# A change to a kernel

A Trainium2 kernel in Tile for eight cores. Each change is traced through the code before it is run; then its result is given, and at the end why.

## The inputs

From the reference program:

~~~python
kernel_name = 'mk_xattn_ffn_d1_seqx_r4_1f0990'
~~~

The reference program's inputs, by name, type and shape, before any split over the cores:

~~~text
x: bfloat16 [16, 256, 512]
ctx_2048: bfloat16 [16, 256, 512]
L0_xattn_Wq: bfloat16 [512, 512]
L0_xattn_bq: bfloat16 [512]
L0_xattn_Wk: bfloat16 [512, 512]
L0_xattn_bk: bfloat16 [512]
L0_xattn_Wv: bfloat16 [512, 512]
L0_xattn_bv: bfloat16 [512]
L0_xattn_Wo: bfloat16 [512, 512]
L0_xattn_bo: bfloat16 [512]
L0_ffn_gate_weight: bfloat16 [8, 512]
L0_ffn_gate_up_weights: bfloat16 [8, 704, 512]
L0_ffn_down_weights: bfloat16 [8, 512, 352]
L0_ffn_shared_gate_up: bfloat16 [1408, 512]
L0_ffn_shared_down: bfloat16 [512, 704]
~~~

## The kernel

This version passes the check below.

~~~python
import concourse.bass as bass
import concourse.tile as tile
from concourse import mybir
from concourse.libnrt import ArmIdentity, get_dma_mask_from_physical
from concourse.masks import make_identity
BF = mybir.dt.bfloat16
F32 = mybir.dt.float32
U32 = mybir.dt.uint32
ALU = mybir.AluOpType
ACTF = mybir.ActivationFunctionType
AX = mybir.AxisListType
R8 = ("core_a", "core_b", "hbm")
GROUPS = [list(range(8))]
NEG = -1.0e30
CAP = 128
NS = 8 * CAP
def input_shard_spec():
    return {
        "x": (R8, None, None),
        "ctx_2048": (R8, None, None),
        "L0_ffn_gate_up_weights": (R8, None, None),
        "L0_ffn_down_weights": (R8, None, None),
        "L0_ffn_shared_gate_up": (R8, None),
        "L0_ffn_shared_down": (R8, None),
    }
def kernel(tc, ins, outs):
    nc = tc.nc
    out = outs[0]
    D = 512
    x_d = ins["x"][:, :, :].rearrange("a s d -> (a s) d").rearrange("(t p) d -> p t d", p=128)
    c_d = ins["ctx_2048"][:, :, :].rearrange("a s d -> (a s) d").rearrange("(t p) d -> p t d", p=128)
    xs = [nc.dram_tensor("xs_scratch%d" % b, [NS, D], BF) for b in range(2)]
    ys = [nc.dram_tensor("ys_scratch%d" % b, [NS, D], BF) for b in range(2)]
    from contextlib import ExitStack
    with ExitStack() as es:
        const = es.enter_context(tc.sbuf_pool(name="const", bufs=1))
        wts = es.enter_context(tc.sbuf_pool(name="wts", bufs=1))
        sml = es.enter_context(tc.sbuf_pool(name="sml", bufs=2))
        psp = es.enter_context(tc.psum_pool(name="ps", bufs=2))
        work_cm = tc.sbuf_pool(name="work", bufs=2)
        work = work_cm.__enter__()
        early_cm = tc.sbuf_pool(name="early", bufs=1)
        early = early_cm.__enter__()
        big_cm = tc.psum_pool(name="psbig", bufs=1)
        bigp = big_cm.__enter__()
        ones = const.tile([128, 128], BF, name="ones")
        nc.vector.memset(ones[:], 1.0)
        ident = const.tile([128, 128], BF, name="ident")
        make_identity(nc, ident[:])
        ctx_sb = wts.tile([128, 4, D], BF, name="ctx_sb", tag="cx")
        x_sb = wts.tile([128, 4, D], BF, name="x_sb", tag="xx")
        wn = {n: early.tile([128, 4, D], BF, name="wn_" + n, tag="wn", bufs=3) for n in "kqvo"}
        dn_w = early.tile([128, 4, D], BF, name="dn_n", tag="wn", bufs=3)
        dn_n = dn_w[:].rearrange("p a b -> p (a b)")[:, 0:4 * 352].rearrange("p (c f) -> p c f", c=4)
        wsrc = {n: ins["L0_xattn_W" + n][:, :].rearrange("(c p) d -> p c d", p=128) for n in "kvqo"}
        gu_n = wts.tile([128, 6, D], BF, name="gu_n", tag="gs")
        sgu_n = early.tile([128, 2, D], BF, name="sgu_n")
        sd_n = early.tile([64, 704], BF, name="sd_n")
        gw_n = early.tile([8, D], BF, name="gw_n")
        brow = early.tile([128, 3, D], BF, name="brow")
        bo_bc = early.tile([128, D], BF, name="bo_bc")
        nc.vector.memset(brow[:], 0.0)
        sgu_src = ins["L0_ffn_shared_gate_up"]
        gu_src = ins["L0_ffn_gate_up_weights"]
        nc.sync.dma_start(out=ctx_sb[:, 0:2], in_=c_d[:, 0:2])
        nc.scalar.dma_start(out=wn["k"][:], in_=wsrc["k"])
        nc.sync.dma_start(out=x_sb[:, 0:2], in_=x_d[:, 0:2])
        nc.scalar.dma_start(out=wn["q"][:], in_=wsrc["q"])
        for i, n in enumerate("kvq"):
            nc.sync.dma_start(out=brow[0:1, i, :], in_=ins["L0_xattn_b" + n][:].rearrange("(o d) -> o d", o=1))
        nc.sync.dma_start(out=wn["v"][:], in_=wsrc["v"])
        nc.sync.dma_start(out=ctx_sb[:, 2:4], in_=c_d[:, 2:4])
        nc.sync.dma_start(out=x_sb[:, 2:4], in_=x_d[:, 2:4])
        nc.sync.dma_start(out=sgu_n[:, 0, :], in_=sgu_src[0:128, :])
        nc.sync.dma_start(out=sgu_n[0:48, 1, :], in_=sgu_src[128:176, :])
        nc.sync.dma_start(out=gu_n[:, 0:5, :], in_=gu_src[0, 0:640, :].rearrange("(c p) d -> p c d", p=128))
        nc.sync.dma_start(out=gu_n[0:64, 5, :], in_=gu_src[0, 640:704, :])
        nc.sync.dma_start(out=bo_bc[:], in_=ins["L0_xattn_bo"][:].rearrange("(o d) -> o d", o=1).to_broadcast([128, D]))
        nc.sync.dma_start(out=sd_n[:], in_=ins["L0_ffn_shared_down"][:, :])
        nc.sync.dma_start(out=gw_n[:], in_=ins["L0_ffn_gate_weight"][:, :])
        nc.sync.dma_start(out=wn["o"][:], in_=wsrc["o"])
        nc.sync.dma_start(out=dn_n, in_=ins["L0_ffn_down_weights"][0, :, :].rearrange("(c p) f -> p c f", p=128))
        mhalf = const.tile([128, 2], F32, name="mhalf")
        nc.vector.memset(mhalf[:], -0.5)
        sel = const.tile([128, 4, 2, 16], BF, name="sel")
        nc.vector.memset(sel[:], 0.0)
        nc.gpsimd.affine_select(out=sel[:], in_=sel[:], pattern=[[0, 4], [-1, 2], [0, 16]],
                                compare_op=ALU.not_equal, fill=1.0, base=0, channel_multiplier=1)
        mneg = const.tile([128, 8, 2, 16], BF, name="mneg")
        nc.vector.memset(mneg[:], NEG)
        nc.gpsimd.affine_select(out=mneg[:], in_=mneg[:], pattern=[[0, 8], [-1, 2], [0, 16]],
                                compare_op=ALU.not_equal, fill=0.0, base=0, channel_multiplier=1)
        nident = const.tile([128, 128], BF, name="nident")
        nc.vector.tensor_scalar(out=nident[:], in0=ident[:], scalar1=-1.0, scalar2=None, op0=ALU.mult)
        zrow = early.tile([128, D], BF, name="zrow")
        nc.vector.memset(zrow[:], 0.0)
        econst = const.tile([128, 2, 8], F32, name="econst")
        nc.vector.memset(econst[:], 2.718281828459045)
        upper = const.tile([128, 128], BF, name="upper")
        iota8 = const.tile([128, 8], F32, name="iota8")
        ebase = const.tile([128, 8], F32, name="ebase")
        def late_consts():
            nc.gpsimd.affine_select(out=upper[:], in_=ones[:], pattern=[[1, 128]],
                                    compare_op=ALU.is_gt, fill=0.0, base=0, channel_multiplier=-1)
            nc.gpsimd.iota(iota128[:], pattern=[[1, 128]], base=0, channel_multiplier=0, allow_small_or_imprecise_dtypes=True)
            nc.gpsimd.iota(iota8[:], pattern=[[1, 8]], base=0, channel_multiplier=0, allow_small_or_imprecise_dtypes=True)
            nc.gpsimd.iota(ebase[:], pattern=[[CAP, 8]], base=0, channel_multiplier=0, allow_small_or_imprecise_dtypes=True)
        flip = [0]
        def evac(o, i):
            flip[0] ^= 1
            if flip[0]:
                nc.vector.tensor_copy(o, i)
            else:
                nc.scalar.copy(o, i)
        def ln_stats(src, nm, power=True):
            st = sml.tile([128, 2, 6], F32, name="st" + nm)
            mv = sml.tile([128, 2, 2], F32, name="mv" + nm)
            rs = sml.tile([128, 2], F32, name="rs" + nm)
            for t in range(2):
                nc.vector.bn_stats(st[:, t], src[:, t])
            for t in range(2):
                nc.vector.bn_aggr(mv[:, t], st[:, t])
            nc.vector.tensor_scalar(out=rs[:], in0=mv[:, :, 1], scalar1=1e-5, scalar2=None, op0=ALU.add)
            if power:
                ln_pow(rs)
            return mv, rs
        def ln_pow(rs):
            nc.gpsimd.tensor_tensor(out=rs[:], in0=rs[:], in1=mhalf[:], op=ALU.pow)
        def ln_norm(dst, src, mr):
            mv, rs = mr
            for t in range(2):
                nc.vector.tensor_scalar(out=dst[:, t], in0=src[:, t], scalar1=mv[:, t, 0:1], scalar2=rs[:, t:t + 1],
                                        op0=ALU.subtract, op1=ALU.mult)
        def tok_T(src, dst, b):
            tp = psp.tile([128, 4, 2, 128], BF, name="tp", tag="tp")
            for t in range(2):
                for c in range(4):
                    nc.tensor.transpose(tp[:, c, t, :], src[:, t, c * 128:(c + 1) * 128], ident[:])
            return tp
        def w_T(src, dst, act=False):
            for c2 in range(2):
                tp = psp.tile([128, 2, 4, 128], BF, name="tp", tag="tp")
                for c in range(2):
                    for r in range(4):
                        nc.tensor.transpose(tp[:, c, r, :], src[:, r, (c2 * 2 + c) * 128:(c2 * 2 + c + 1) * 128], ident[:])
                (nc.vector.tensor_copy if act is None or (c2 and not act) else nc.scalar.copy)(dst[:, c2 * 2:c2 * 2 + 2, :], tp[:].rearrange("p c r k -> p c (r k)"))
        ctxT = early.tile([128, 4, D], BF, name="ctxT")
        xn = early.tile([128, 4, D], BF, name="xn", tag="xn")
        xnT = early.tile([128, 4, D], BF, name="xnT", tag="xnT")
        ctxV = {b: early.tile([128, 4, 256], BF, name="ctxV", tag="ctxV", bufs=2) for b in range(2)}
        guT = early.tile([128, 4, 704], BF, name="guT")
        sguT = early.tile([128, 4, 176], BF, name="sguT")
        KT = early.tile([128, 4, D], BF, name="KT")
        QT = early.tile([128, 4, D], BF, name="QT")
        V2 = early.tile([128, 4, D], BF, name="V2")
        wT = {n: early.tile([128, 4, D], BF, name="wT_" + n, tag="wT", bufs=3) for n in "kqvo"}
        x1 = wts.tile([128, 4, D], F32, name="x1")
        def project(n, lhs, bias_idx):
            p = psp.tile([128, D], F32, name="mm", tag="mm")
            for c in range(4):
                nc.tensor.matmul(p[:], lhsT=lhs(c), rhs=wT[n][:, c, :], start=(c == 0), stop=(c == 3 and bias_idx is None))
            if bias_idx is not None:
                nc.tensor.matmul(p[:], lhsT=ones[:], rhs=brow[:, bias_idx, :], start=False, stop=True)
            return p
        def do_K(t):
            p = project("k", lambda c: ctxT[:, c, t * 128:(t + 1) * 128], 0)
            s = work.tile([128, D], BF, name="k_sb", tag="pj", bufs=3)
            nc.scalar.copy(s[:], p[:])
            nc.vector.transpose(KT[:, t, :].rearrange("p (q h) -> p h q", h=16), s[:])
        def do_Q(t):
            p = project("q", lambda c: xnT[:, c, t * 128:(t + 1) * 128], 2)
            s = work.tile([128, D], BF, name="q_sb", tag="pj", bufs=3)
            nc.scalar.copy(s[:], p[:])
            nc.vector.transpose(QT[:, t, :].rearrange("p (q h) -> p h q", h=16), s[:])
        def do_V(t):
            return do_V2(t, do_V1(t))
        def do_V1(t):
            p = project("v", lambda c: ctxV[t // 2][:, c, (t % 2) * 128:(t % 2 + 1) * 128], 1)
            s = work.tile([128, D], BF, name="v_sb", tag="vsb", bufs=2)
            nc.scalar.copy(s[:], p[:])
            return s
        def do_V2(t, s):
            do_V2b(t, do_V2a(s))
        def do_V2a(s):
            vt = work.tile([128, D], BF, name="vt", tag="pj", bufs=3)
            nc.vector.transpose(vt[:], s[:])
            return vt
        def do_V2b(t, vt):
            nc.vector.transpose(V2[:, t, :], vt[:].rearrange("p (g b s) -> p b s g", g=16, s=2))
        def ctx_T(b):
            tp = tok_T(ctx_sb[:, 2 * b:2 * b + 2], None, b)
            nc.vector.tensor_copy(ctxT[:, :, b * 256:(b + 1) * 256], tp[:].rearrange("p c t k -> p c (t k)"))
            for t in range(2):
                nc.scalar.copy(ctxV[b][:, :, t * 128:(t + 1) * 128].rearrange("p c (g j e) -> p c g j e", j=4, g=4),
                               tp[:, :, t, :].rearrange("p c (j g e) -> p c g j e", j=4, g=4))
        def xn_T(b):
            tp = tok_T(xn[:, 2 * b:2 * b + 2], None, b)
            nc.scalar.copy(xnT[:, :, b * 256:(b + 1) * 256], tp[:].rearrange("p c t k -> p c (t k)"))
        S = bigp.tile([128, 4, 2, 256], F32, name="big", tag="big", bufs=1)
        def scores(b):
            for j in range(4):
                nc.tensor.matmul(S[:, j, b, :], lhsT=sel[:].rearrange("p c s h -> p (c s h)"),
                                 rhs=mneg[:].rearrange("p b s g -> p (b s g)"), start=True, stop=False, skip_group_check=True)
            for tt in range(2):
                t = b * 2 + tt
                for i in range(4):
                    for c in range(4):
                        for j in range(4):
                            o = (8 * c + 2 * i) * 16
                            nc.tensor.matmul(S[32 * c:32 * c + 32, j, b, tt * 128 + i * 32: tt * 128 + i * 32 + 32],
                                             lhsT=QT[32 * j:32 * j + 32, t, o:o + 32], rhs=KT[32 * j:32 * j + 32, t, o:o + 32],
                                             start=False, stop=True, skip_group_check=True,
                                             tile_position=(32 * j, 32 * c))
        def softmax_a(b):
            Sv = S[:, :, b, :].rearrange("p j (b k) -> p j b k", k=32)
            mx = sml.tile([128, 4, 8], BF, name="mx")
            nc.vector.tensor_reduce(out=mx[:], in_=Sv, axis=AX.X, op=ALU.max)
            return mx
        def softmax_a2(b, mx):
            Sv = S[:, :, b, :].rearrange("p j (b k) -> p j b k", k=32)
            for j in range(4):
                nc.tensor.matmul(S[:, j, b, :].rearrange("p (b k) -> p b k", k=32), lhsT=nident[:],
                                 rhs=mx[:, j, :].unsqueeze(2).to_broadcast([128, 8, 32]), start=False, stop=True, skip_group_check=True)
            ex = work.tile([128, 4, 8, 32], BF, name="ex", bufs=1)
            nc.scalar.activation(ex[:], Sv, ACTF.Exp)
            return ex
        def softmax_b(ex):
            sm = sml.tile([128, 4, 8], F32, name="sm")
            nc.vector.tensor_reduce(out=sm[:], in_=ex[:], axis=AX.X, op=ALU.add)
            nc.vector.reciprocal(sm[:], sm[:])
            return sm
        def softmax_b2(ex, sm):
            nc.vector.tensor_tensor(out=ex[:], in0=ex[:], in1=sm[:].unsqueeze(3).to_broadcast([128, 4, 8, 32]), op=ALU.mult)
        def softmax_c(ex):
            wt_ = work.tile([128, 4, 8, 32], BF, name="wgtT", bufs=1)
            nc.vector.transpose(wt_[:].rearrange("p j b k -> p (j b k)"), ex[:].rearrange("p j b k -> p (j b k)"))
            return wt_
        def av(b, wt_):
            for tt in range(2):
                t = b * 2 + tt
                v2 = V2[:, t, :].rearrange("p (b d) -> p b d", d=32)
                for i in range(4):
                    for j in range(4):
                        for c in range(4):
                            ov = S[32 * j:32 * j + 32, c, b, tt * 128:(tt + 1) * 128].rearrange("p (h e) -> p e h", h=16)
                            nc.tensor.matmul(ov[:, 2 * i:2 * i + 2, :],
                                             lhsT=v2[32 * c:32 * c + 32, j * 4 + i, :],
                                             rhs=wt_[32 * c:32 * c + 32, j, tt * 4 + i, :],
                                             start=True, stop=True, skip_group_check=True,
                                             tile_position=(32 * c, 32 * j))
            osb = work.tile([128, 2, 16, 4, 8], BF, name="osb", bufs=1)
            at = work.tile([128, 2, D], BF, name="at", bufs=1)
            for tt in range(2):
                nc.scalar.copy(osb[:, tt].rearrange("p h c e -> p c h e"),
                                   S[:, :, b, tt * 128:(tt + 1) * 128].rearrange("p c (h e) -> p c h e", h=16))
                nc.vector.transpose(at[:, tt], osb[:, tt].rearrange("p h c e -> p (h c e)"))
            return at
        def at_T(b, at):
            tp = psp.tile([128, 4, 2, 128], BF, name="tp", tag="tp")
            for t in range(2):
                for c in range(4):
                    nc.tensor.transpose(tp[:, c, t, :], at[:, t, c * 128:(c + 1) * 128], ident[:])
            atT = work.tile([128, 4, 2, 128], BF, name="atT", bufs=1)
            nc.scalar.copy(atT[:], tp[:])
            return atT
        def o_proj(b, atT):
            for t in range(2):
                p = project("o", lambda c: atT[:, c, t, :], None)
                nc.vector.tensor_tensor(out=x1[:, 2 * b + t, :], in0=p[:], in1=x1[:, 2 * b + t, :], op=ALU.add)
            return ln_stats(x1[:, 2 * b:2 * b + 2, :], "b", power=(b == 0))
        def o_norm(b, mr):
            ln_norm(h2[:, 2 * b:2 * b + 2, :], x1[:, 2 * b:2 * b + 2, :], mr)
        def h2_T(b):
            tp = psp.tile([128, 4, 2, 128], BF, name="tp", tag="tp")
            for t in range(2):
                for c in range(4):
                    nc.tensor.transpose(tp[:, c, t, :], h2[:, 2 * b + t, c * 128:(c + 1) * 128], ident[:])
            nc.vector.tensor_copy(h2T[:, :, b * 256:(b + 1) * 256], tp[:].rearrange("p c t k -> p c (t k)"))
        dnT = wts.tile([128, 3, D], BF, name="dnT")
        sdT = wts.tile([128, 6, 64], BF, name="sdT")
        nc.vector.memset(dnT[0:32, 2, :], 0.0)
        nc.vector.memset(sdT[0:64, 5, :], 0.0)
        gwT = wts.tile([128, 4, 8], BF, name="gwT")
        a_gu = wts.tile([128, 8, 4 * 704], BF, name="a_gu")
        a_dn = wts.tile([128, 8, 3 * D], BF, name="a_dn")
        a_sgu = wts.tile([128, 4, 1408], BF, name="a_sgu")
        a_sd = wts.tile([128, 8, 6 * 64], BF, name="a_sd")
        def sgu_T():
            tp = psp.tile([128, 4, 176], BF, name="tp", tag="tp")
            for c in range(4):
                nc.tensor.transpose(tp[:, c, 0:128], sgu_n[:, 0, c * 128:(c + 1) * 128], ident[:])
                nc.tensor.transpose(tp[:, c, 128:176], sgu_n[0:48, 1, c * 128:(c + 1) * 128], ident[0:48, 0:48])
            nc.scalar.copy(sguT[:], tp[:])
        def gw_T():
            tp = psp.tile([128, 4, 8], BF, name="tp", tag="tp")
            for c in range(4):
                nc.tensor.transpose(tp[:, c, :], gw_n[:, c * 128:(c + 1) * 128], ident[0:8, 0:8])
            nc.scalar.copy(gwT[:], tp[:])
        def gu_T():
            for c in range(4):
                tp = psp.tile([128, 704], BF, name="tp", tag="tp")
                for r in range(6):
                    pr = 128 if r < 5 else 64
                    nc.tensor.transpose(tp[:, r * 128:r * 128 + pr], gu_n[0:pr, r, c * 128:(c + 1) * 128], ident[0:pr, 0:pr])
                nc.scalar.copy(guT[:, c, :], tp[:])
        def dn_T(part):
            if part:
                return dn_Tb((1, 2))
            tp = psp.tile([128, 6, 64], BF, name="tp", tag="tp")
            for f in range(6):
                f0 = f * 128 if f < 5 else 576
                nc.tensor.transpose(tp[:, f, :], sd_n[:, f0:f0 + 128], ident[0:64, 0:64])
            nc.scalar.copy(sdT[:, 0:5, :], tp[:, 0:5, :])
            nc.scalar.copy(sdT[64:128, 5, :], tp[64:128, 5, :])
            dn_Tb((0,))
        def dn_Tb(fs):
            for f in fs:
                f0 = (0, 128, 224)[f]
                tp = psp.tile([128, 4, 128], BF, name="tp", tag="tp")
                for c in range(4):
                    nc.tensor.transpose(tp[:, c, :], dn_n[:, c, f0:f0 + 128], ident[:])
                tpv = tp[:].rearrange("p c k -> p (c k)")
                if f < 2:
                    nc.scalar.copy(dnT[:, f, :], tpv)
                else:
                    nc.scalar.copy(dnT[32:64, f, :], tpv[32:64])
                    nc.scalar.copy(dnT[64:128, f, :], tpv[64:128])
        Mall = wts.tile([128, 4, 8], BF, name="Mall")
        idx_s = wts.tile([128, 8], U32, name="idx_s")
        idx_g = wts.tile([128, 8], U32, name="idx_g")
        wgt2 = wts.tile([128, 4, 2], F32, name="wgt2")
        lgs = wts.tile([128, 4, 8], F32, name="lgs")
        m8s = wts.tile([128, 4, 8], F32, name="m8s")
        okm = wts.tile([128, 4, 2], F32, name="okm")
        ohall = wts.tile([128, 4, 2, 8], F32, name="ohall")
        nmax = wts.tile([1, 2], F32, name="nmax")
        nmaxf = wts.tile([1, 1], F32, name="nmaxf")
        cntu = wts.tile([1, 2, 9], U32, name="cntu")
        rkl = wts.tile([128, 2, 4], F32, name="rkl")
        m6 = wts.tile([128, 2, 2], F32, name="m6")
        iota128 = wts.tile([128, 128], BF, name="iota128")
        last_dve = {}
        scat = [[], []]
        SYNC = mybir.DependencyInfo(mybir.DependencyClass.Sync, mybir.DependencyReason.DATA)
        def gating(b, fill=lambda k: None):
            ts_ = (2 * b, 2 * b + 1)
            lp = psp.tile([128, 2, 8], F32, name="mm", tag="mm")
            for k, t in enumerate(ts_):
                for c in range(4):
                    nc.tensor.matmul(lp[:, k, :], lhsT=h2T[:, c, t * 128:(t + 1) * 128], rhs=gwT[:, c, :], start=(c == 0), stop=(c == 3))
            lg = lgs[:, 2 * b:2 * b + 2, :]
            nc.vector.tensor_copy(lg, lp[:])
            ix = sml.tile([128, 2, 8], U32, name="ix")
            for k, t in enumerate(ts_):
                nc.vector.max(m8s[:, t, :], lgs[:, t, :])
            for k, t in enumerate(ts_):
                nc.vector.max_index(ix[:, k, :], m8s[:, t, :], lgs[:, t, :])
            fill(0)
            ixf = sml.tile([128, 2, 2], F32, name="ixf")
            nc.vector.tensor_copy(ixf[:], ix[:, :, 0:2])
            fill(1)
            oh = ohall[:, 2 * b:2 * b + 2]
            nc.vector.tensor_tensor(out=oh, in0=iota8[:].unsqueeze(1).unsqueeze(1).to_broadcast([128, 2, 2, 8]),
                                    in1=ixf[:].unsqueeze(3).to_broadcast([128, 2, 2, 8]), op=ALU.is_equal)
            nc.vector.tensor_tensor(out=Mall[:, 2 * b:2 * b + 2, :], in0=oh[:, :, 0, :], in1=oh[:, :, 1, :], op=ALU.add)
            return ixf
        def gating2(b, ixf, fill=lambda k: None):
            ts_ = (2 * b, 2 * b + 1)
            oh = ohall[:, 2 * b:2 * b + 2]
            rp = psp.tile([128, 3, 8], F32, name="mm", tag="mm")
            nc.tensor.matmul(rp[:, 0, :], lhsT=upper[:], rhs=Mall[:, 2 * b, :], start=True, stop=True)
            nc.tensor.matmul(rp[:, 1, :], lhsT=ones[:], rhs=Mall[:, 2 * b, :], start=True, stop=False)
            nc.tensor.matmul(rp[:, 1, :], lhsT=upper[:], rhs=Mall[:, 2 * b + 1, :], start=False, stop=True)
            nc.tensor.matmul(rp[:, 2, :], lhsT=ones[:], rhs=Mall[:, 2 * b, :], start=True, stop=False)
            nc.tensor.matmul(rp[:, 2, :], lhsT=ones[:], rhs=Mall[:, 2 * b + 1, :], start=False, stop=True)
            rk = sml.tile([128, 2, 8], F32, name="rk")
            nc.vector.tensor_tensor(out=rk[:], in0=rp[:, 0:2], in1=ebase[:].unsqueeze(1).to_broadcast([128, 2, 8]), op=ALU.add)
            if b == 1:
                nc.vector.tensor_scalar(out=m6[:], in0=ixf[:], scalar1=4.0, scalar2=None, op0=ALU.is_lt)
                nc.vector.tensor_tensor(out=rkl[:], in0=rk[:, :, 4:8], in1=ebase[:, 4:8].unsqueeze(1).to_broadcast([128, 2, 4]), op=ALU.subtract)
            cnt = sml.tile([1, 8], F32, name="cnt")
            nc.scalar.copy(cnt[:], rp[0:1, 2, :])
            pr = sml.tile([128, 2, 2, 8], F32, name="pr")
            nc.vector.tensor_tensor(out=pr[:], in0=oh, in1=rk[:].unsqueeze(2).to_broadcast([128, 2, 2, 8]), op=ALU.mult)
            sl = sml.tile([128, 2, 2], F32, name="sl")
            nc.vector.tensor_reduce(out=sl[:], in_=pr[:], axis=AX.X, op=ALU.add)
            fill(0)
            r_ = sml.tile([128, 2, 2], F32, name="r_")
            nc.vector.scalar_tensor_tensor(out=r_[:], in0=ixf[:], scalar=-float(CAP), in1=sl[:], op0=ALU.mult, op1=ALU.add)
            ok = okm[:, 2 * b:2 * b + 2, :]
            nc.vector.tensor_scalar(out=ok, in0=r_[:], scalar1=float(CAP), scalar2=None, op0=ALU.is_lt)
            fill(1)
            gi = idx_g[:, 4 * b:4 * b + 4].rearrange("p (k a) -> p k a", a=2)
            if b == 0:
                nc.vector.tensor_tensor(out=gi, in0=sl[:], in1=ok, op=ALU.mult)
            else:
                okg = sml.tile([128, 2, 2], F32, name="okg")
                nc.vector.tensor_tensor(out=okg[:], in0=ok, in1=m6[:], op=ALU.mult)
                nc.vector.tensor_tensor(out=gi, in0=sl[:], in1=okg[:], op=ALU.mult)
            ov = sml.tile([128, 2, 2], F32, name="ov")
            nc.vector.tensor_scalar(out=ov[:], in0=r_[:], scalar1=float(CAP), scalar2=100000.0, op0=ALU.is_ge, op1=ALU.mult)
            nc.vector.tensor_tensor(out=idx_s[:, 4 * b:4 * b + 4].rearrange("p (k a) -> p k a", a=2), in0=sl[:], in1=ov[:], op=ALU.add)
            for k, t in enumerate(ts_):
                for a in range(2):
                    col = 2 * t + a
                    sc = nc.gpsimd.indirect_dma_start(out=xs[b][:, :], out_offset=bass.IndirectOffsetOnAxis(ap=idx_s[:, col:col + 1], axis=0),
                                                      in_=h2[:, t, :], in_offset=None, bounds_check=NS - 1, oob_is_err=False)
                    tc.add_manual_dep(sc.ins, zf[b].ins.name, SYNC, reason="zero rows first")
                    for p_ in scat[b]:
                        tc.declare_no_dep(sc.ins, p_.ins, reason="slots are distinct rows")
                    scat[b].append(sc)
            fill(2)
            nc.vector.tensor_scalar(out=cntu[:, b, 1:9], in0=cnt[:], scalar1=16.0, scalar2=float(CAP), op0=ALU.max, op1=ALU.min)
            nc.vector.tensor_reduce(out=nmax[:, b:b + 1], in_=cnt[:], axis=AX.X, op=ALU.max)
            if b == 1:
                nc.vector.tensor_tensor(out=nmaxf[:], in0=nmax[:, 0:1], in1=nmax[:, 1:2], op=ALU.max)
                nc.vector.tensor_scalar(out=nmaxf[:], in0=nmaxf[:], scalar1=float(CAP), scalar2=None, op0=ALU.is_gt)
                nc.vector.tensor_scalar(out=cntu[:, 1, 0:1], in0=nmaxf[:], scalar1=16.0, scalar2=None, op0=ALU.add)
        def gate_w(b, ee):
            ts2 = slice(2 * b, 2 * b + 2)
            wr = choice_weights_b(ee)
            nc.vector.tensor_tensor(out=wgt2[:, ts2], in0=wr[:], in1=okm[:, ts2], op=ALU.mult)
        def one_hot(t, first):
            if first:
                w4 = sml.tile([128, 2, 2, 4], F32, name="w4")
                nc.vector.tensor_tensor(out=w4[:], in0=ohall[:, 2:4, :, 4:8], in1=wgt2[:, 2:4].unsqueeze(3).to_broadcast([128, 2, 2, 4]), op=ALU.mult)
                nc.vector.tensor_tensor(out=wl[:], in0=w4[:, :, 0], in1=w4[:, :, 1], op=ALU.add)
                nc.vector.tensor_tensor(out=wgt2[:, 2:4], in0=wgt2[:, 2:4], in1=m6[:], op=ALU.mult)
            P = late.tile([128, 4, 128], BF, name="P", bufs=2)
            for q in range(4):
                nc.vector.tensor_scalar(out=P[:, q], in0=iota128[:], scalar1=rkl[:, t, q:q + 1], scalar2=wl[:, t, q:q + 1],
                                        op0=ALU.is_equal, op1=ALU.mult)
            return P
        def one_hot_T(t, P):
            tp = psp.tile([128, 4, 128], BF, name="tp", tag="tp")
            for q in range(4):
                nc.tensor.transpose(tp[:, q], P[:, q], ident[:])
            nc.scalar.copy(PT[:, t], tp[:])
        def choice_weights_a(b, nm="ee"):
            ts2 = slice(2 * b, 2 * b + 2)
            ee = sml.tile([128, 2, 8], F32, name=nm)
            nc.vector.tensor_tensor(out=ee[:], in0=m8s[:, ts2], in1=m8s[:, ts2, 0:1].to_broadcast([128, 2, 8]), op=ALU.subtract)
            nc.gpsimd.tensor_tensor(out=ee[:], in0=econst[:], in1=ee[:], op=ALU.pow)
            return ee
        def choice_weights_b(ee):
            es_ = sml.tile([128, 2], F32, name="es")
            wr = sml.tile([128, 2, 2], F32, name="wr")
            nc.vector.tensor_reduce(out=es_[:], in_=ee[:], axis=AX.X, op=ALU.add)
            nc.vector.reciprocal(es_[:], es_[:])
            nc.vector.tensor_tensor(out=wr[:], in0=ee[:, :, 0:2], in1=es_[:].unsqueeze(2).to_broadcast([128, 2, 2]), op=ALU.mult)
            return wr
        def overflow():
            cw = sml.tile([128, 4, 8], F32, name="cw", bufs=1)
            for b in range(2):
                ts2 = slice(2 * b, 2 * b + 2)
                wr = choice_weights_b(choice_weights_a(b, "eeo"))
                no = sml.tile([128, 2, 2], F32, name="no")
                nc.vector.tensor_scalar(out=no[:], in0=okm[:, ts2], scalar1=-1.0, scalar2=1.0, op0=ALU.mult, op1=ALU.add)
                nc.vector.tensor_tensor(out=no[:], in0=no[:], in1=wr[:], op=ALU.mult)
                w8 = sml.tile([128, 2, 2, 8], F32, name="w8")
                nc.vector.tensor_tensor(out=w8[:], in0=ohall[:, ts2], in1=no[:].unsqueeze(3).to_broadcast([128, 2, 2, 8]), op=ALU.mult)
                nc.vector.tensor_tensor(out=cw[:, ts2], in0=w8[:, :, 0], in1=w8[:, :, 1], op=ALU.add)
            with tc.For_i(0, 8, 1) as e:
                ee_ = bass.ds(e, 1)
                ge = every[3][:].rearrange("p a b -> p (a b)")[:, 0:4 * 704]
                de = every[2][:].rearrange("p a b -> p (a b)")[:, 0:3 * D]
                ce = sml.tile([128, 4], F32, name="ce", bufs=1)
                nc.vector.tensor_copy(ge.unsqueeze(1), a_gu[:, ee_, :])
                nc.vector.tensor_copy(de.unsqueeze(1), a_dn[:, ee_, :])
                nc.vector.tensor_copy(ce[:].unsqueeze(2), cw[:, :, ee_])
                for b in range(2):
                    ad = sml.tile([128, 3, 256], BF, name="ad", bufs=1)
                    for i, f0 in enumerate((0, 128, 224)):
                        p = psp.tile([128, 2, 256], F32, name="mm", tag="mm")
                        for k in range(2):
                            for c in range(4):
                                nc.tensor.matmul(p[:, k, :], lhsT=ge[:, c * 704 + 352 * k + f0:c * 704 + 352 * k + f0 + 128],
                                                 rhs=h2T[:, c, b * 256:(b + 1) * 256], start=(c == 0), stop=(c == 3))
                        sg = sml.tile([128, 256], BF, name="sg", tag="sg", bufs=3)
                        nc.scalar.activation(sg[:], p[:, 0, :], ACTF.Silu)
                        nc.vector.tensor_tensor(out=ad[:, i, :], in0=p[:, 1, :], in1=sg[:], op=ALU.mult)
                    for k in range(2):
                        pd = psp.tile([128, D], F32, name="mm", tag="mm")
                        for i in range(3):
                            nc.tensor.matmul(pd[:], lhsT=ad[:, i, k * 128:(k + 1) * 128], rhs=de[:, i * D:(i + 1) * D],
                                             start=(i == 0), stop=(i == 2))
                        t = 2 * b + k
                        nc.vector.scalar_tensor_tensor(out=x1[:, t, :], in0=pd[:], scalar=ce[:, t:t + 1], in1=x1[:, t, :],
                                                       op0=ALU.mult, op1=ALU.add)
        sch = (0, 128, 256, 384, 512, 576)
        def shared_gu(b, i0=0, i1=6, pool=False):
            for i, f0 in enumerate(sch):
                if not i0 <= i < i1:
                    continue
                p = psp.tile([128, 2, 256], F32, name="mm", tag="mm")
                for k in range(2):
                    for c in range(4):
                        nc.tensor.matmul(p[:, k, :], lhsT=a_sgu[:, c, 704 * k + f0:704 * k + f0 + 128],
                                         rhs=h2T[:, c, b * 256:(b + 1) * 256], start=(c == 0), stop=(c == 3))
                sg = sml.tile([128, 256], BF, name="sg", tag="sg", bufs=3)
                if pool:
                    sg = sgp[:, i, :]
                else:
                    sg = sg[:]
                nc.scalar.activation(sg, p[:, 0, :], ACTF.Silu)
                o = sact[:, i, b * 256:(b + 1) * 256]
                if pool:
                    up = upp[:, i, :]
                    nc.scalar.copy(up, p[:, 1, :])
                    prods.append((o, up, sg))
                else:
                    nc.vector.tensor_tensor(out=o, in0=p[:, 1, :], in1=sg, op=ALU.mult)
        prods = []
        def do_prods():
            while prods:
                o, up, sg = prods.pop(0)
                nc.gpsimd.tensor_tensor(out=o, in0=up, in1=sg, op=ALU.mult)
        def load_xg(b):
            xg = late.tile([128, 8, D], BF, name="xg", tag="xg", bufs=1)
            lds = []
            for g in range(2):
                ld = nc.sync.dma_start(out=xg[:, 4 * g:4 * g + 4, :], in_=xs[b][g * 512:(g + 1) * 512, :].rearrange("(n p) d -> p n d", p=128))
                lds.append(ld)
                for p_ in scat[b]:
                    tc.add_manual_dep(ld.ins, p_.ins.name, SYNC, reason="all rows are in place")
            return xg, lds
        def xg_T(xg, xgT, pair, act=None):
            tp = psp.tile([128, 4, 2, 128], BF, name="tp", tag="tp")
            for k in range(2):
                for c in range(4):
                    nc.tensor.transpose(tp[:, c, k, :], xg[:, 2 * pair + k, c * 128:(c + 1) * 128], ident[:])
            (evac if act is None else nc.scalar.copy if act else nc.vector.tensor_copy)(xgT[:, :, pair * 256:(pair + 1) * 256], tp[:].rearrange("p c t k -> p c (t k)"))
        def slot_shapes(b, n=None):
            if n is None:
                _, n = nc.values_load_multi_w_load_instructions(cntu[0:1, b, 1:9], engines=[EV.PE], min_val=16, max_val=CAP,
                                                                skip_runtime_bounds_check_because="counts are clamped to 16..CAP")
            sr = [nc.tensor.shape_register(8 * b + e) for e in range(8)]
            for e in range(8):
                nc.tensor.move_shape([sr[e]], [[(1, n[e])]])
            return sr
        def routed_gu(pair, xgT, sr, i0=0, i1=3):
            for i, f0 in enumerate((0, 128, 224)):
                if not i0 <= i < i1:
                    continue
                p = gup[(pair * 3 + i) % 2]
                for k in range(2):
                    for q in range(2):
                        e = 2 * pair + q
                        for c in range(4):
                            nc.tensor.matmul(p[:, k, q, :].shape_from_register(sr[e]),
                                             lhsT=a_gu[:, e, c * 704 + 352 * k + f0:c * 704 + 352 * k + f0 + 128],
                                             rhs=xgT[:, c, e * CAP:(e + 1) * CAP].shape_from_register(sr[e]), start=(c == 0), stop=(c == 3))
                sg = sml.tile([128, 256], BF, name="sg", tag="sg", bufs=3)
                nc.scalar.activation(sg[:], p[:, 0].rearrange("p q n -> p (q n)"), ACTF.Silu)
                nc.vector.tensor_tensor(out=actR[:, i, pair * 256:(pair + 1) * 256], in0=p[:, 1].rearrange("p q n -> p (q n)"), in1=sg[:], op=ALU.mult)
        def routed_down(b, pair, keep=False):
            yt = late.tile([128, 2, D], BF, name="yt", tag="yt", bufs=4)
            for q in range(2):
                e = 2 * pair + q
                pd = psp.tile([128, D], F32, name="mm", tag="mm") if keep else psf.tile([128, D], F32, name="pd", tag="pd")
                for i in range(3):
                    nc.tensor.matmul(pd[:], lhsT=actR[:, i, e * CAP:(e + 1) * CAP], rhs=a_dn[:, e, i * D:(i + 1) * D],
                                     start=(i == 0), stop=(i == 2))
                (nc.vector.tensor_copy if q else nc.scalar.copy)(yt[:, q, :], pd[:])
            if keep:
                return yt
            nc.sync.dma_start(out=ys[b][pair * 256:(pair + 1) * 256, :].rearrange("(m p) d -> p m d", p=128), in_=yt[:])
        def gathers(b):
            gt = [late.tile([128, D], BF, name="gt%d" % k, tag="gt%d" % k, bufs=1) for k in range(4)]
            for k in range(4):
                g_ = nc.gpsimd.indirect_dma_start(out=gt[k][:], out_offset=None, in_=ys[b][:, :],
                                             in_offset=bass.IndirectOffsetOnAxis(ap=idx_g[:, 4 * b + k:4 * b + k + 1], axis=0),
                                             bounds_check=NS - 1, oob_is_err=False)
                if k == 1:
                    second = g_
            return gt + [second]
        def shared_down(b, last=False, ks=(0, 1)):
            pds = []
            for k in ks:
                t = 2 * b + k
                pd = psf.tile([128, D], F32, name="pd", tag="pd")
                for i in range(6):
                    nc.tensor.matmul(pd[:], lhsT=sact[:, i, t * 128:(t + 1) * 128], rhs=a_sd[:, :, i * 64:(i + 1) * 64],
                                     start=(i == 0), stop=(i == 5 and not last))
                if not last:
                    nc.vector.tensor_tensor(out=x1[:, t, :], in0=pd[:], in1=x1[:, t, :], op=ALU.add)
                pds.append(pd)
            return pds
        def combine(b, gt, k):
            t = 2 * b + k
            for a in range(2):
                o = ob[t][:] if a and b == 0 else x1[:, t, :]
                if t == 3:
                    nc.vector.scalar_tensor_tensor(out=o, in0=gt[2 * k + a][:], scalar=wgt2[:, t, a:a + 1], in1=x1[:, t, :], op0=ALU.mult, op1=ALU.add)
                    continue
                wy = late.tile([128, D], F32, name="wy", bufs=2)
                nc.scalar.mul(wy[:], gt[2 * k + a][:], wgt2[:, t, a:a + 1])
                nc.gpsimd.tensor_tensor(out=o, in0=wy[:], in1=x1[:, t, :], op=ALU.add)
        EV = mybir.EngineType
        with tc.manual_schedule(engines={EV.DVE, EV.Activation, EV.PE, EV.Pool, EV.SP}), \
                tc.collective(replica_groups=GROUPS, shared_outs=[a_sgu[:], a_gu[:], a_sd[:], a_dn[:]], sems=4) as cc:
            warm = psp.tile([128, D], F32, name="mm", tag="mm")
            for k in range(22):
                nc.tensor.matmul(warm[:, 0:128], lhsT=ones[:], rhs=ones[:], start=True, stop=True)
            ctx_T(0)
            for k in range(6):
                nc.tensor.matmul(warm[:, 0:128], lhsT=ones[:], rhs=ones[:], start=True, stop=True)
            mr = ln_stats(x_sb[:, 0:2], "a")
            w_T(wn["k"], wT["k"])
            ln_norm(xn[:, 0:2], x_sb[:, 0:2], mr)
            do_K(0)
            do_K(1)
            xn_T(0)
            w_T(wn["q"], wT["q"])
            late_consts()
            ctx_T(1)
            mr = ln_stats(x_sb[:, 2:4], "a")
            do_Q(0)
            do_Q(1)
            ln_norm(xn[:, 2:4], x_sb[:, 2:4], mr)
            w_T(wn["v"], wT["v"])
            scores(0)
            xn_T(1)
            sv0 = do_V1(0)
            mx0 = softmax_a(0)
            ex0 = softmax_a2(0, mx0)
            sv1 = do_V1(1)
            do_V2(0, sv0)
            softmax_b2(ex0, softmax_b(ex0))
            wt0 = softmax_c(ex0)
            gw_T()
            sgu_T()
            i0 = cc.remote_dma_broadcast_einops(a_sgu[:], sguT[:], remote_sem=cc.sems[0], repeat="R p c f -> S p c (R f)")
            gu_T()
            i1 = cc.remote_dma_broadcast_einops(a_gu[:], guT[:].rearrange("p c f -> p (c f)"), remote_sem=cc.sems[1], repeat="R p f -> S p R f")
            cc.wait_inc(cc.sems[0], i0, acquire=[a_sgu[:]])
            cc.wait_inc(cc.sems[1], i1, acquire=[a_gu[:]])
            do_V2(1, sv1)
            do_K(2)
            w_T(wn["o"], wT["o"])
            do_K(3)
            at0 = av(0, wt0)
            for t in range(4):
                nc.gpsimd.tensor_tensor(out=x1[:, t, :], in0=x_sb[:, t, :], in1=bo_bc[:], op=ALU.add)
            do_Q(2)
            atT0 = at_T(0, at0)
            do_Q(3)
            mr0 = o_proj(0, atT0)
            scores(1)
            h2 = wts.tile([128, 4, D], BF, name="h2", tag="xx")
            h2T = wts.tile([128, 4, D], BF, name="h2T", tag="cx")
            sact = wts.tile([128, 6, D], BF, name="sact", tag="gs")
            zf = []
            for b in range(2):
                zf.append(nc.sync.dma_start(out=xs[b][:, :].rearrange("(n p) d -> p n d", p=128), in_=zrow[:].unsqueeze(1).to_broadcast([128, NS // 128, D])))
            sv2 = do_V1(2)
            mx1 = softmax_a(1)
            dn_T(0)
            sv3 = do_V1(3)
            dn_T(1)
            i2 = cc.remote_dma_broadcast_einops(a_dn[:], dnT[:].rearrange("p c f -> p (c f)"), remote_sem=cc.sems[2], repeat="R p f -> S p R f")
            i3 = cc.remote_dma_broadcast_einops(a_sd[:], sdT[:].rearrange("p c f -> p (c f)"), remote_sem=cc.sems[3], repeat="R p f -> S p R f")
            cc.wait_inc(cc.sems[2], i2, acquire=[a_dn[:]])
            cc.wait_inc(cc.sems[3], i3, acquire=[a_sd[:]])
            o_norm(0, mr0)
            ex1 = softmax_a2(1, mx1)
            do_V2(2, sv2)
            h2_T(0)
            sgp = early.tile([128, 8, 256], BF, name="sgp", tag="xn")
            upp = early.tile([128, 8, 256], BF, name="upp", tag="xnT")
            ixf0 = gating(0)
            vt3 = do_V2a(sv3)
            shared_gu(0, 0, 1, True)
            gating2(0, ixf0)
            do_prods()
            sm1 = softmax_b(ex1)
            shared_gu(0, 1, 3, True)
            softmax_b2(ex1, sm1)
            wt1 = softmax_c(ex1)
            do_V2b(3, vt3)
            shared_gu(0, 3, 6, True)
            do_prods()
            at1 = av(1, wt1)
            big_cm.__exit__(None, None, None)
            psf = es.enter_context(tc.tile_pool(name="psffn", bufs=2, space=bass.MemoryType.PSUM, reuse_waits="tile"))
            atT1 = at_T(1, at1)
            shared_down(0, ks=(0,))
            mr1 = o_proj(1, atT1)
            early_cm.__exit__(None, None, None)
            work_cm.__exit__(None, None, None)
            late = es.enter_context(tc.tile_pool(name="late", bufs=1, reuse_waits="tile"))
            every = [None] * 4
            for t in range(2):
                every[t] = late.tile([128, 8, D], BF, name="every%d" % t)
            ob = [late.tile([128, D], BF, name="ob%d" % t) for t in range(4)]
            wl = wts.tile([128, 2, 4], F32, name="wl")
            PT = late.tile([128, 2, 4, 128], BF, name="PT")
            xg0, lds = load_xg(0)
            ln_pow(mr1[1])
            ee0 = choice_weights_a(0)
            actR = late.tile([128, 3, NS], BF, name="actR")
            o_d = out[:, :, :].rearrange("a s d -> (a s) d").rearrange("(r t p) d -> p r t d", r=8, p=128)
            gup = [psf.tile([128, 2, 2, 128], F32, name="gu%d" % k, tag="gu%d" % k, bufs=1) for k in range(2)]
            for k in range(2):
                nc.scalar.mul(gup[k][:].rearrange("p a b c -> p (a b c)"), x1[:, 0, :], 0.0)
            shared_down(0, ks=(1,))
            xgT0 = late.tile([128, 4, NS], BF, name="xgT", tag="xgT", bufs=2)
            sr0 = slot_shapes(0)
            xg_T(xg0, xgT0, 0, True)
            xg_T(xg0, xgT0, 1, True)
            o_norm(1, mr1)
            routed_gu(0, xgT0, sr0, 0, 2)
            h2_T(1)
            routed_gu(0, xgT0, sr0, 2, 3)
            ixf1 = gating(1, lambda k: routed_gu(1, xgT0, sr0, k, k + 1))
            xg_T(xg0, xgT0, 2, True)
            def f1(k):
                if k == 0:
                    routed_gu(1, xgT0, sr0, 2, 3)
                if k == 1:
                    xg_T(xg0, xgT0, 3, True)
                    routed_gu(2, xgT0, sr0, 0, 1)
                if k == 2:
                    routed_gu(2, xgT0, sr0, 1, 2)
            gating2(1, ixf1, f1)
            ee1 = choice_weights_a(1)
            gate_w(0, ee0)
            routed_down(0, 0)
            routed_gu(2, xgT0, sr0, 2, 3)
            routed_gu(3, xgT0, sr0, 0, 1)
            routed_down(0, 1)
            routed_gu(3, xgT0, sr0, 1, 3)
            xg1, _ = load_xg(1)
            routed_down(0, 2)
            shared_gu(1, 0, 1)
            routed_down(0, 3)
            gt0 = gathers(0)
            shared_gu(1, 1, 2)
            every[2:4] = [late.tile([128, 8, D], BF, name="every%d" % t) for t in (2, 3)]
        _, nn = nc.values_load_multi_w_load_instructions(cntu[0:1, 1, :], min_val=16, max_val=CAP,
                                                         skip_runtime_bounds_check_because="clamped to 16..CAP, the flag is 16 or 17")
        with tc.If(nn[0] > 16):
            overflow()
        with tc.collective(replica_groups=GROUPS, shared_outs=[e[:] for e in every], sems=4) as cc, \
                tc.manual_schedule(engines={EV.DVE, EV.Activation, EV.PE, EV.Pool}):
            def route(arm):
                chip = [ArmIdentity(int(arm) - int(arm) % 8 + q, n=128) for q in range(8)]
                dst = next(a for a in chip if a.logical % 8 == 0)
                return arm.logical % 8, dst, [get_dma_mask_from_physical(a.pa.phys, dst.pa.phys) for a in chip if a != dst]
            def p2p(arm, ts):
                r, dst, _ = route(arm)
                for t in ts:
                    cc.remote_dma(every[t][:, r, :], ob[t][:], remote_sem=cc.sems[t], pid=dst.pa.pnc, routing_id=dst.pa.rid,
                                  dma_engine_mask=get_dma_mask_from_physical(arm.pa.phys, dst.pa.phys))
            sr1 = slot_shapes(1, nn[1:])
            xgT1 = late.tile([128, 4, NS], BF, name="xgT", tag="xgT", bufs=2)
            shared_gu(1, 2, 3)
            xg_T(xg1, xgT1, 0, True)
            gate_w(1, ee1)
            P0 = one_hot(0, True)
            xg_T(xg1, xgT1, 1, True)
            shared_gu(1, 3, 4)
            routed_gu(0, xgT1, sr1, 0, 1)
            P1 = one_hot(1, False)
            routed_gu(0, xgT1, sr1, 1, 2)
            one_hot_T(0, P0)
            shared_gu(1, 4, 5)
            routed_gu(0, xgT1, sr1, 2, 3)
            combine(0, gt0, 0)
            one_hot_T(1, P1)
            routed_gu(1, xgT1, sr1, 0, 1)
            routed_down(1, 0)
            combine(0, gt0, 1)
            for arm in tc.SwitchCoreId([EV.Pool], n=128):
                if arm.logical % 8:
                    p2p(arm, (0, 1))
                else:
                    cc.wait_entry_barrier(synchronizes=[e[:] for e in every])
            routed_gu(1, xgT1, sr1, 1, 3)
            xg_T(xg1, xgT1, 2, True)
            shared_gu(1, 5, 6)
            routed_down(1, 1)
            gt1 = gathers(1)
            pds = []
            routed_gu(2, xgT1, sr1, 0, 2)
            xg_T(xg1, xgT1, 3, False)
            routed_gu(2, xgT1, sr1, 2, 3)
            routed_gu(3, xgT1, sr1, 0, 1)
            ys_l = [routed_down(1, 2, keep=True)]
            routed_gu(3, xgT1, sr1, 1, 3)
            combine(1, gt1, 0)
            ys_l.append(routed_down(1, 3, keep=True))
            combine(1, gt1, 1)
            for k in range(2):
                pds[k:] = shared_down(1, last=True, ks=(k,))
                for q in range(4):
                    nc.tensor.matmul(pds[k][:], lhsT=PT[:, k, q], rhs=ys_l[q // 2][:, q % 2, :], start=False, stop=(q == 3))
                nc.vector.tensor_tensor(out=ob[2 + k][:], in0=pds[k][:], in1=x1[:, 2 + k, :], op=ALU.add)
            for arm in tc.SwitchCoreId([EV.Pool, EV.SP], n=128):
                r, dst, masks = route(arm)
                if r:
                    p2p(arm, (2, 3))
                    continue
                for t in range(4):
                    cc.wait_inc(cc.sems[t], sum(bin(m).count("1") for m in masks), acquire=[every[t][:]])
                    st = nc.sync.dma_start(out=o_d[:, 1:8, t, :], in_=every[t][:, 1:8, :])
                    nc.sync.dma_start(out=o_d[:, 0, t, :], in_=ob[t][:])
                    if t == 1:
                        tc.add_manual_dep(st.ins, gt1[4].ins.name, SYNC, reason="the gathers are urgent, the store is not")
~~~

## The check

Each version is built for the chip and then run in the instruction-level simulator with its race detector on. The run must end, and the outputs must be finite and agree with the reference within bounds. A version can fail by a data race, a semaphore race, a deadlock, NaN or inf, wrong values, a read of memory that it has not written, or a refusal by the build. The simulator fills memory that was never written with NaN and refuses most reads of bytes that still belong to an earlier tile. Tile gives a tile its slot at its first write; tiles of one tag take their slots in the order in which the code first writes them, while other ready work may be reordered; a deadlock over slots is found when the kernel is built.

## Change 1, to the kernel above

~~~diff
--- before.py
+++ after.py
@@ -86,9 +86,9 @@
         nc.vector.memset(sel[:], 0.0)
         nc.gpsimd.affine_select(out=sel[:], in_=sel[:], pattern=[[0, 4], [-1, 2], [0, 16]],
                                 compare_op=ALU.not_equal, fill=1.0, base=0, channel_multiplier=1)
-        mneg = const.tile([128, 8, 2, 16], BF, name="mneg")
+        mneg = const.tile([128, 2, 16, 8], BF, name="mneg")
         nc.vector.memset(mneg[:], NEG)
-        nc.gpsimd.affine_select(out=mneg[:], in_=mneg[:], pattern=[[0, 8], [-1, 2], [0, 16]],
+        nc.gpsimd.affine_select(out=mneg[:], in_=mneg[:], pattern=[[-1, 2], [0, 16], [0, 8]],
                                 compare_op=ALU.not_equal, fill=0.0, base=0, channel_multiplier=1)
         nident = const.tile([128, 128], BF, name="nident")
         nc.vector.tensor_scalar(out=nident[:], in0=ident[:], scalar1=-1.0, scalar2=None, op0=ALU.mult)
@@ -200,40 +200,41 @@
         def scores(b):
             for j in range(4):
                 nc.tensor.matmul(S[:, j, b, :], lhsT=sel[:].rearrange("p c s h -> p (c s h)"),
-                                 rhs=mneg[:].rearrange("p b s g -> p (b s g)"), start=True, stop=False, skip_group_check=True)
+                                 rhs=mneg[:].rearrange("p s g b -> p (s g b)"), start=True, stop=False, skip_group_check=True)
             for tt in range(2):
                 t = b * 2 + tt
                 for i in range(4):
                     for c in range(4):
                         for j in range(4):
                             o = (8 * c + 2 * i) * 16
-                            nc.tensor.matmul(S[32 * c:32 * c + 32, j, b, tt * 128 + i * 32: tt * 128 + i * 32 + 32],
+                            nc.tensor.matmul(S[32 * c:32 * c + 32, j, b, :].rearrange("p (k e) -> p e k", e=8)[:, tt * 4 + i, :],
                                              lhsT=QT[32 * j:32 * j + 32, t, o:o + 32], rhs=KT[32 * j:32 * j + 32, t, o:o + 32],
                                              start=False, stop=True, skip_group_check=True,
                                              tile_position=(32 * j, 32 * c))
         def softmax_a(b):
-            Sv = S[:, :, b, :].rearrange("p j (b k) -> p j b k", k=32)
+            Sv = S[:, :, b, :].rearrange("p j (k b) -> p j b k", k=32)
             mx = sml.tile([128, 4, 8], BF, name="mx")
             nc.vector.tensor_reduce(out=mx[:], in_=Sv, axis=AX.X, op=ALU.max)
             return mx
         def softmax_a2(b, mx):
-            Sv = S[:, :, b, :].rearrange("p j (b k) -> p j b k", k=32)
+            Sv = S[:, :, b, :].rearrange("p j (k b) -> p j k b", k=32)
             for j in range(4):
-                nc.tensor.matmul(S[:, j, b, :].rearrange("p (b k) -> p b k", k=32), lhsT=nident[:],
-                                 rhs=mx[:, j, :].unsqueeze(2).to_broadcast([128, 8, 32]), start=False, stop=True, skip_group_check=True)
-            ex = work.tile([128, 4, 8, 32], BF, name="ex", bufs=1)
+                nc.tensor.matmul(S[:, j, b, :].rearrange("p (k b) -> p k b", k=32), lhsT=nident[:],
+                                 rhs=mx[:, j, :].unsqueeze(1).to_broadcast([128, 32, 8]), start=False, stop=True, skip_group_check=True)
+            ex = work.tile([128, 4, 32, 8], BF, name="ex", bufs=1)
             nc.scalar.activation(ex[:], Sv, ACTF.Exp)
             return ex
         def softmax_b(ex):
             sm = sml.tile([128, 4, 8], F32, name="sm")
-            nc.vector.tensor_reduce(out=sm[:], in_=ex[:], axis=AX.X, op=ALU.add)
-            nc.vector.reciprocal(sm[:], sm[:])
-            return sm
+            nc.vector.tensor_reduce(out=sm[:], in_=ex[:].rearrange("p j k b -> p j b k"), axis=AX.X, op=ALU.add)
+            rm = sml.tile([128, 4, 8], BF, name="rm")
+            nc.vector.reciprocal(rm[:], sm[:])
+            return rm
         def softmax_b2(ex, sm):
-            nc.vector.tensor_tensor(out=ex[:], in0=ex[:], in1=sm[:].unsqueeze(3).to_broadcast([128, 4, 8, 32]), op=ALU.mult)
+            nc.vector.tensor_tensor(out=ex[:], in0=ex[:], in1=sm[:].unsqueeze(2).to_broadcast([128, 4, 32, 8]), op=ALU.mult)
         def softmax_c(ex):
             wt_ = work.tile([128, 4, 8, 32], BF, name="wgtT", bufs=1)
-            nc.vector.transpose(wt_[:].rearrange("p j b k -> p (j b k)"), ex[:].rearrange("p j b k -> p (j b k)"))
+            nc.vector.transpose(wt_[:], ex[:].rearrange("p j k b -> p j b k"))
             return wt_
         def av(b, wt_):
             for tt in range(2):
@@ -803,7 +804,7 @@
                     continue
                 for t in range(4):
                     cc.wait_inc(cc.sems[t], sum(bin(m).count("1") for m in masks), acquire=[every[t][:]])
+                    nc.sync.dma_start(out=o_d[:, 0, t, :], in_=ob[t][:])
                     st = nc.sync.dma_start(out=o_d[:, 1:8, t, :], in_=every[t][:, 1:8, :])
-                    nc.sync.dma_start(out=o_d[:, 0, t, :], in_=ob[t][:])
                     if t == 1:
                         tc.add_manual_dep(st.ins, gt1[4].ins.name, SYNC, reason="the gathers are urgent, the store is not")
~~~

### Trace

1. The diff, hunk by hunk.
 - `mneg` goes from [128, 8, 2, 16] to [128, 2, 16, 8]; the select pattern follows (const pool, same 512 bytes).
 - `scores`: the mask matmul's rhs is flattened as (s g b), and each score matmul writes a stride-8 view of the same half bank of `S`.
 - `softmax_a`: view (k b). `softmax_a2`: view, broadcast axis and the shape of `ex` change.
 - `softmax_b`: strided sum, and a new bf16 tile `rm` in `sml` which is returned. `softmax_b2`: broadcast over axis 2.
 - `softmax_c`: a strided 4-D input to the transpose; `wt_` keeps its shape.
 - Final loop: the `ob[t]` store moves ahead of the `every[t]` store.

2. The mask. `pattern=[[-1, 2], [0, 16], [0, 8]]` with `channel_multiplier=1` and base 0 gives the value p - s. Where it is nonzero, NEG stays; where p == s, 0.0 is written. Element (s, g, b) sits at (s*16+g)*8+b. With key k = s*16+g, that is column k*8+b. The old tile placed the same value at b*32+k. The tile is memset in full before the select, and the three pattern counts 2, 16, 8 match the free shape. The mask matmul streams 256 contiguous columns into `S[:, j, b, :]`, which is 1024 bytes, half of bank j.

3. The score writes. `S[..., j, b, :].rearrange("p (k e) -> p e k", e=8)[:, tt * 4 + i, :]` has 32 elements at step 8.
 - First trip, tt=0, i=0: columns 0, 8, ..., 248.
 - Middle, tt=0, i=3: e=3, columns 3, 11, ..., 251.
 - Last, tt=1, i=3: e=7, columns 7, 15, ..., 255.

 All eight e values together cover 256 columns once. Mask column k*8+e and score column k*8+e agree. Each lhsT/rhs pair is unchanged, so the block e means what it meant.

4. Does accumulation still add at the strided columns? The mask matmul with `start=True` clears bank j's bits on all four quadrants, then sets them on its 256 columns. The score matmuls have `start=False`. The Trainium skill's PSUM page says a matmul without the first flag adds where the bit is set, and that a strided output addresses only its own columns. All 256 are set, so each score adds to its mask. `scores(1)` clears bits of half b=0 too, but `av(0)` precedes it on PE and wrote with `start=True, stop=True`; nothing accumulates there later. Between `scores(1)` and `softmax_a2(1, mx1)` the PE work targets `psp` tiles, so the bits of half 1 survive.

5. Can the strided, slower writes make two row tiles meet in one bank? Row tile is 32*j and the bank is j; column tile is c with quadrant c. Different j always means a different bank, as the index `S[32 * c:32 * c + 32, j, b, :]` shows. `av` uses row tile c with bank c. Between the two, both softmax reads and the nident matmul sit on tracked dependencies of `S`. A strided PSUM destination is also already in `av`: `.rearrange("p (h e) -> p e h", h=16)`. The cost is speed only.

6. Maximum and subtraction. In `softmax_a` the view "p j (k b) -> p j b k" is [128, 4, 8, 32] with steps 512, 1, 8; reducing X gives one maximum per (j, b). `mx[:, j, :].unsqueeze(1).to_broadcast([128, 32, 8])` streams element (k, b) = mx[j, b] into column k*8+b. This matches the output view [128, 32, 8], and 256 elements meet 256. `Exp` reads `Sv` as [128, 4, 32, 8] (steps 512, 8, 1) and fills `ex` of the same shape, all 1024 elements. The size of `ex` stays 2048 bytes.

7. Sum and reciprocal. The reduce reads `ex` as "p j b k" with steps 256, 1, 8, and writes fp32 `sm`; the accumulation is therefore not in low precision. `rm` is a reciprocal output, elementwise, written in full as 32 bf16 values before any read. It is a new tag in `sml` with bufs=2 and two writes in all; the growth is small. It lies in SBUF, so the narrow-write rule for PSUM does not apply. `sm` is read once, by the reciprocal. Callers pass the return value: `softmax_b2(ex0, softmax_b(ex0))` and `softmax_b2(ex1, sm1)` both receive `rm`.

8. Is bf16 in the reciprocal too coarse? Rounding gives a relative error of at most about 2^-8 per (row, block). The weights were rounded to bf16 after the product anyway, and `V2`, `atT` and `wT` are bf16. The attention term is then added to x in fp32 `x1`. A routing flip would need two gate logits closer than noise the bf16 path already has. The numeric bounds are not printed, so a small doubt stays, no more.

9. Normalisation. `rm.unsqueeze(2).to_broadcast([128, 4, 32, 8])` gives element (j, k, b) = rm[j, b], matching `ex`'s layout. Output and `in0` are the identical view, in place with no shift; with two tensor inputs the skill's VectorE page allows no two-port mode, so the half-split hazard of overlapping operands does not arise.

10. The transpose. Its input "p j k b -> p j b k" has shape [128, 4, 8, 32], steps 256, 1, 8; each 32-element run is one block (j, b) over k. Block (j, b) lands at `wt_[:, j, b, :]`, 32x32 per partition quadrant, as before. Would a strided 4-D source be refused? `do_V2b` passes `vt[:].rearrange("p (g b s) -> p b s g", g=16, s=2)`, also three free dims with a strided inner one, streamed in view order. Elements are 2 bytes on both sides. `av` then reads `wt_[32 * c:32 * c + 32, j, tt * 4 + i, :]`, i.e. e = tt*4+i, the very block written in step 3. Source and destination are different tiles.

11. The final stores. On the root core, for each t, `wait_inc` still stands first, then `ob[t]` goes to `o_d[:, 0, t, :]`, then `every[t][:, 1:8, :]` to `o_d[:, 1:8, t, :]`. The destinations are disjoint, so their order is free. `st` still names the `every` store, and at t == 1 the dependency on `gt1[4]` remains on it. Does the earlier `ob[1]` store lose a needed wait? Its source is written by `combine(0, gt0, 1)`, a tile dependency unrelated to `gt1`. For t=2 and 3, `ob` is written by the VectorE adds, likewise tracked. The second gather of `gathers(1)` was issued on Pool before this block, so no cycle forms through SP.

12. Weighing. Mask, scores, maxima, exponentials, sums and weights all agree on column k*8+e, and the transpose restores the old `wt_` layout. The riskiest new access is that transpose's strided source, closed by the same kind of view in `do_V2b`. The remaining doubts are bf16 `rm` against unseen bounds and an unseen builder check on it. The forecast is a pass.

Verdict before the run: it passes the check (chance of passing: 88 in 100).

### Result

The version was refused by the build.

~~~text
ValueError: Not accumulating in float32! This might be a precision bug. Fix or silence `with nc.allow_low_precision(reason=...):`
~~~

## Trying a fix

The message refuses an instruction whose result is not float32; it names no line and prints no numbers. In `softmax_b` the sum still writes `sm`, an F32 tile, and in `softmax_a` the maximum wrote the BF tile `mx` before the change too, so neither is new. The new narrow result is `nc.vector.reciprocal(rm[:], sm[:])`, where the change made `rm` BF; the old line wrote the reciprocal back into F32 `sm`. On low precision, step 7 looked only at the sum. The repair chosen here is to supply an F32 reciprocal, and still give `softmax_b2` the bf16 factor that the change introduced. Taking the reciprocal in `sm` and then rounding it by `tensor_copy` into `rm` does both. The reciprocal in `choice_weights_b` already writes the F32 tile `es_`, so it needs no repair.

~~~diff
--- before.py
+++ after.py
@@ -229,5 +229,6 @@
             nc.vector.tensor_reduce(out=sm[:], in_=ex[:].rearrange("p j k b -> p j b k"), axis=AX.X, op=ALU.add)
             rm = sml.tile([128, 4, 8], BF, name="rm")
-            nc.vector.reciprocal(rm[:], sm[:])
+            nc.vector.reciprocal(sm[:], sm[:])
+            nc.vector.tensor_copy(rm[:], sm[:])
             return rm
         def softmax_b2(ex, sm):
~~~

The reciprocal again has an F32 output, as in the passing kernel, and the copy writes all 32 elements of `rm` before the product reads them. No tile or space is added, and VectorE gains two small instructions. What could still fail is hidden behind the build stop: the strided source of the transpose, the stride-8 score writes, or the rounded factor against unseen bounds. All three looked sound when recounted. Chance of passing: 86 in 100.

The patched version passed the check.

The run confirms that the bf16 output of the reciprocal was what the build refused: the patch touches nothing else and the version passes; it was not run on a chip. The patch only satisfies the builder's rule, since the reciprocal now writes F32 `sm` and `tensor_copy` narrows it. The factor that `softmax_b2` reads is still an F32 reciprocal rounded to bf16, because VectorE computes in FP32 internally, so the patch adds no precision to the result. The bf16 factor `rm` and the rest of the change stay, at the price of one more VectorE instruction per call of `softmax_b`.

## Why change 1 failed

The builder applies its low-precision rule to a bf16 output of `reciprocal`, although a reciprocal sums nothing and the sum before it is in F32. That rule is read from the message and from the run of the patch. Before the change the call worked in place on the F32 tile `sm`, so its output gave the check nothing to object to.

On a chip. The build refuses this version, so no program exists and nothing reaches a chip.

The trace in hindsight. Step 7 stopped short: that the sum is in F32 does not settle whether the build accepts the next call. It called the reciprocal "elementwise" and, for the bf16 output `rm`, considered only the PSUM write rule. It did not ask whether the builder would accept a bf16 output from `reciprocal`.

The printed code showed the place to doubt: the one VectorE call whose output changed from F32 to BF in this change is `nc.vector.reciprocal(rm[:], sm[:])`, and the other reciprocal in the kernel, `nc.vector.reciprocal(es_[:], es_[:])`, writes F32. No line of the kernel before the change shows `reciprocal` with a bf16 output, and the check counts a refusal by the build as a failure.

Step 8 weighed the rounding of `rm` only as a numeric matter, and step 12 left "an unseen builder check on it" as a remainder; that check refused the version, so the forecast of a pass in step 12 was false. The layouts of steps 2, 3, 6, 9 and 10 stand unchanged in the patched version, which passed.

To carry over. When a change narrows the output of a VectorE `reciprocal` from float32 to bf16, expect the build to refuse it unless the call stands under `nc.allow_low_precision`, even though the operation itself sums nothing. A float32 sum just before it does not satisfy the check; a float32 reciprocal followed by a `tensor_copy` into the bf16 tile does.
